# A change to a kernel

A Trainium2 kernel in Tile for eight cores. Each change is traced through the code before it is run; then its result is given, and at the end why.

## The inputs

From the reference program:

~~~python
kernel_name = 'mk_adaln_d1_jaxref_r8_9987db'
~~~

The reference program's inputs, by name, type and shape, before any split over the cores:

~~~text
L0_attn_x: bfloat16 [2, 1024, 128]
L0_attn_w_down_q: bfloat16 [64, 128]
L0_attn_w_down_kv: bfloat16 [64, 128]
L0_attn_w_up_q: bfloat16 [1024, 64]
L0_attn_w_up_k: bfloat16 [1024, 64]
L0_attn_w_up_v: bfloat16 [1024, 64]
L0_attn_w_out: bfloat16 [128, 1024]
L0_attn_ln_scale: bfloat16 [128]
L0_attn_ln_bias: bfloat16 [128]
L0_ffn_gate_w: bfloat16 [128, 8]
L0_ffn_gate_b: bfloat16 [8]
L0_ffn_w1: bfloat16 [8, 128, 512]
L0_ffn_b1: bfloat16 [8, 512]
L0_ffn_w2: bfloat16 [8, 512, 128]
L0_ffn_b2: bfloat16 [8, 128]
L0_c: bfloat16 [2, 128]
L0_wmod: bfloat16 [128, 768]
~~~

## The kernel

This version passes the check below.

~~~python
import numpy as np
import concourse.bass as bass
from concourse import mybir
F32 = mybir.dt.float32
BF = mybir.dt.bfloat16
H16 = mybir.dt.float16
AF = mybir.ActivationFunctionType
OP = mybir.AluOpType
AX = mybir.AxisListType
ALPHA = 0.42
C0 = 30.0
def input_shard_spec():
    return {
        "L0_attn_x": ("core_a", ("core_b", "hbm"), None),
        "L0_c": ("core_a", None),
        "L0_attn_w_up_q": ("hbm", None),
        "L0_attn_w_up_k": ("hbm", None),
        "L0_attn_w_up_v": ("hbm", None),
        "L0_attn_w_out": (None, "hbm"),
    }
def _rope_table():
    inv = 1.0 / 10000.0 ** (np.arange(0, 64, 2, dtype=np.float32) / 64)
    fr = np.outer(np.arange(1024, dtype=np.float32), inv)
    cos = np.concatenate([np.cos(fr), np.cos(fr)], -1)[:, ::2]
    sin = np.concatenate([np.sin(fr), np.sin(fr)], -1)[:, ::2]
    tab = np.zeros((4, 128, 512), np.float16)
    for b in range(4):
        col = np.arange(256)
        tok = 256 * b + 2 * (col % 128) + col // 128
        for p in range(128):
            d = p % 64
            tab[b, p, :256] = cos[tok, d // 2]
            tab[b, p, 256:] = sin[tok, d // 2] * (1.0 if d % 2 else -1.0)
    return tab.reshape(512, 512)
def _consts():
    c = np.zeros((128, 128 + 128 + 32), np.float16)
    c[:, :128] = np.eye(128)
    perm = np.zeros((128, 128))
    for i in range(128):
        perm[i, i ^ 1] = 1
    c[:, 128:256] = perm
    for p in range(128):
        for i in range(4):
            c[p, 256 + i * 8 + 2 * i + p // 64] = 1
    return c
def kernel(tc, ins, outs):
    nc = tc.nc
    out = outs[0]
    tab_d = nc.inline_tensor(_rope_table(), name="rope_tab")
    con_d = nc.inline_tensor(_consts(), name="con_tab")
    groups = [list(range(8))]
    from contextlib import ExitStack
    with ExitStack() as es:
        P = es.enter_context(tc.sbuf_pool(name="persist", bufs=1))
        W = es.enter_context(tc.sbuf_pool(name="work", bufs=3))
        PB = es.enter_context(tc.sbuf_pool(name="pbuf", bufs=4))
        ps = es.enter_context(tc.psum_pool(name="ps", bufs=2))
        po = es.enter_context(tc.psum_pool(name="po", bufs=2))
        pm = es.enter_context(tc.psum_pool(name="pm", bufs=2))
        def T(shape, dt, name):
            return P.tile(shape, dt, name=name)
        X = T([128, 2, 128], BF, "X")
        ccol = T([128, 1], BF, "ccol")
        wmod = T([128, 768], BF, "wmod")
        wd = T([128, 128], BF, "wd")
        con = T([128, 288], H16, "con")
        lnsb = T([128, 2], BF, "lnsb")
        wqk = T([128, 4, 128], BF, "wqk")
        nc.sync.dma_start(out=X[:], in_=ins["L0_attn_x"][:, :, :].rearrange("b (p t) d -> p (b t) d", p=128))
        nc.scalar.dma_start(out=ccol[:], in_=ins["L0_c"][:, :].rearrange("o d -> d o"))
        nc.gpsimd.dma_start(out=wd[0:64, :], in_=ins["L0_attn_w_down_q"][:, :])
        nc.sync.dma_start(out=con[:], in_=con_d[:, :])
        nc.gpsimd.dma_start(out=wd[64:128, :], in_=ins["L0_attn_w_down_kv"][:, :])
        nc.scalar.dma_start(out=wmod[:], in_=ins["L0_wmod"][:, :])
        nc.sync.dma_start(out=wqk[:, :, 0:64], in_=ins["L0_attn_w_up_q"][:, :].rearrange("(n p) c -> p n c", p=128))
        nc.gpsimd.dma_start(out=lnsb[:, 0:1], in_=ins["L0_attn_ln_scale"][:].unsqueeze(1))
        nc.gpsimd.dma_start(out=lnsb[:, 1:2], in_=ins["L0_attn_ln_bias"][:].unsqueeze(1))
        nc.sync.dma_start(out=wqk[:, :, 64:128], in_=ins["L0_attn_w_up_k"][:, :].rearrange("(n p) c -> p n c", p=128))
        nc.scalar.preload_act_table_set("natural_log_exp_and_others")
        pid = nc.partition_id()
        r4 = pid % 4
        blocks = [r4, 3 - (r4 + 2) % 4, (r4 + 2) % 4, 3 - r4]
        slots = [nc.s_assert_within(pid - r4 + b, 0, 7) for b in blocks]
        px = slots[1]
        CS = T([128, 4, 512], H16, "CS")
        for i in range(4):
            nc.sync.dma_start(out=CS[:, i, :], in_=tab_d[bass.ds(blocks[i] * 128, 128), :])
        wv = T([128, 4, 64], BF, "wv")
        wo = T([128, 512], BF, "wo")
        ET = mybir.EngineType
        es.enter_context(tc.manual_schedule(engines={ET.PE, ET.Activation, ET.DVE, ET.Pool}))
        QK = T([128, 8, 1536], H16, "QK")
        CK = T([128, 8, 66], H16, "CK")
        dum = T([128, 512], H16, "dum")
        nc.vector.memset(dum[:], 0.0)
        nc.gpsimd.memset(QK[64:128, :, 256:512], 8.0 * C0 / 63.0)
        nc.gpsimd.memset(CK[:], 1.0)
        nc.gpsimd.memset(QK[64:128, :, 512:768], -1.0)
        nc.vector.memset(QK[64:128, :, 0:256], -1.0)
        eps = T([128, 1], F32, "eps")
        nc.vector.memset(eps[:], 1e-5)
        tiny = T([128, 1], F32, "tiny")
        nc.vector.memset(tiny[:], 1e-18)
        lna = T([128, 1], F32, "lna")
        nc.vector.memset(lna[:], float(np.log(ALPHA / np.sqrt(128.0))))
        idh = con[:, 0:128]
        idb = T([128, 128], BF, "idb")
        pmb = T([128, 128], BF, "pmb")
        sel = T([128, 4, 8], BF, "sel")
        dps = po.tile([128, 512], F32, name="o")
        def warm(n, dst):
            for _ in range(n):
                nc.tensor.matmul(dst, dum[:, 0:128], dum[:], start=True, stop=True)
        warm(8, dps[:])
        def stats(src, nm):
            st = P.tile([128, 2, 6], F32, name=nm + "s")
            mv = P.tile([128, 2, 2], F32, name=nm + "v")
            rs = P.tile([128, 2], F32, name=nm + "r")
            for t in range(2):
                nc.vector.bn_stats(st[:, t, :], src[:, t, :])
            for t in range(2):
                nc.vector.bn_aggr(mv[:, t, :], st[:, t, :])
            nc.scalar.activation(rs[:], mv[:, :, 1], AF.Ln, bias=eps[:])
            nc.scalar.activation(rs[:], rs[:], AF.Exp, scale=-0.5)
            return mv, rs
        sl = T([128, 4], F32, "sl")
        nc.scalar.activation(sl[:, 0:1], ccol[:], AF.Exp, scale=-1.0)
        mv, rs = stats(X, "l1")
        nc.vector.tensor_scalar(sl[:, 1:2], sl[:, 0:1], 1.0, None, OP.add)
        nc.vector.reciprocal(sl[:, 2:3], sl[:, 1:2])
        sbc = T([128, 128], H16, "sbc")
        nc.vector.tensor_scalar(sbc[:], ccol[:].broadcast_to([128, 128]), sl[:, 2:3], None, OP.mult)
        mps = ps.tile([128, 1024], F32, name="s")
        nc.tensor.matmul(mps[:, 0:512], sbc[:], wmod[:, 0:512], start=True, stop=True)
        nc.tensor.matmul(mps[:, 512:768], sbc[:], wmod[:, 512:768], start=True, stop=True)
        warm(2, dps[:])
        MOD = T([128, 6, 128], F32, "MOD")
        a1h = T([128, 128], H16, "a1h")
        sah = T([128, 128], H16, "sah")
        H = T([128, 2, 128], H16, "H")
        z = T([128, 2, 128], H16, "z")
        nc.scalar.activation(a1h[:], mps[:, 128:256], AF.Identity, bias=1.0)
        nc.scalar.copy(sah[:], mps[:, 0:128])
        nc.vector.tensor_copy(idb[:], con[:, 0:128])
        for t in range(2):
            nc.vector.tensor_scalar(z[:, t, :], X[:, t, :], mv[:, t, 0:1], rs[:, t:t + 1], OP.subtract, OP.mult)
        nc.vector.tensor_copy(pmb[:], con[:, 128:256])
        nc.vector.tensor_tensor(z[:], z[:], a1h[:].unsqueeze(1).broadcast_to([128, 2, 128]), OP.mult)
        nc.vector.tensor_tensor(H[:], z[:], sah[:].unsqueeze(1).broadcast_to([128, 2, 128]), OP.add)
        wdp = pm.tile([128, 512], F32, name="m")
        wdpb = wdp[:].bitcast(BF)
        nc.tensor.transpose(wdpb[:, 0:128], wd[:], idb[:])
        wdT = T([128, 128], H16, "wdT")
        nc.scalar.copy(wdT[:], wdpb[:, 0:128])
        lns32 = T([128, 1], F32, "lns32")
        nc.scalar.copy(lns32[:], lnsb[:, 0:1])
        wdTs = T([128, 128], H16, "wdTs")
        nc.scalar.activation(wdTs[:], wdpb[:, 0:128], AF.Copy, scale=lns32[:])
        cbp = pm.tile([128, 512], F32, name="m")
        nc.tensor.matmul(cbp[:, 0:1], wdT[:], lnsb[:, 1:2], start=True, stop=True)
        cbias = T([128, 1], F32, "cbias")
        nc.scalar.copy(cbias[:], cbp[:, 0:1])
        WT = []
        wps = []
        for idm in (idb, pmb):
            pp = pm.tile([128, 512], F32, name="m")
            pb = pp[:].bitcast(BF)
            for i in range(4):
                nc.tensor.transpose(pb[:, i * 128:(i + 1) * 128], wqk[:, i, :], idm[:])
            wps.append(pb)
        WQ, WK, WQs, WKs = (T([128, 512], H16, n) for n in ("WQ", "WK", "WQs", "WKs"))
        nc.gpsimd.memset(WK[0:64, :], 0.0)
        nc.gpsimd.memset(WQ[64:128, :], 0.0)
        nc.gpsimd.memset(WKs[0:64, :], 0.0)
        nc.gpsimd.memset(WQs[64:128, :], 0.0)
        nc.scalar.copy(WK[64:128, :], wps[0][64:128, 0:512])
        warm(6, dps[:])
        mv, rs = stats(H, "l2")
        nc.vector.tensor_copy(sel[:].rearrange("p a b -> p (a b)"), con[:, 256:288])
        n2 = T([128, 2, 128], H16, "n2")
        nc.scalar.copy(WQ[0:64, :], wps[0][0:64, 0:512])
        nc.scalar.copy(WKs[64:128, :], wps[1][64:128, 0:512])
        nc.scalar.copy(WQs[0:64, :], wps[1][0:64, 0:512])
        nc.scalar.copy(MOD[:, 2:6].rearrange("p a b -> p (a b)"), mps[:, 256:768])
        pp = pm.tile([128, 512], F32, name="m")
        pb = pp[:].bitcast(H16)
        for t in range(2):
            nc.vector.tensor_scalar(n2[:, t, :], H[:, t, :], mv[:, t, 0:1], rs[:, t:t + 1], OP.subtract, OP.mult)
            nc.tensor.transpose(pb[:, t * 128:(t + 1) * 128], n2[:, t, :], idh)
        warm(2, dps[:])
        hT = T([128, 256], H16, "hT")
        nc.vector.tensor_copy(hT[:], pb[:, 0:256])
        cT = T([128, 4, 256], H16, "cT")
        pp = pm.tile([128, 512], F32, name="m")
        nc.tensor.matmul(pp[:, 0:256], wdTs[:], hT[:], start=True, stop=True)
        warm(2, dps[:])
        nc.vector.tensor_scalar(cT[:, 0, :], pp[:, 0:256], cbias[:], None, OP.add)
        every = T([128, 8, 256], H16, "every")
        with tc.collective(replica_groups=groups, shared_outs=[every[:]], sems=1) as cc:
            (recv,) = cc.sems
            cc.remote_dma_broadcast_einops(every[:], cT[:, 0, :], remote_sem=recv, repeat="R p f -> S p R f")
            cc.wait_inc(recv, 16, acquire=[every[:]])
        nc.gpsimd.memset(QK[64:128, :, 1024:1536], -1.0)
        nc.gpsimd.memset(QK[64:128, :, 768:1024], 8.0 * C0 / 63.0)
        def ckblock(bs):
            pp = pm.tile([128, 512], F32, name="m")
            pb = pp[:].bitcast(H16)
            n = 2 * len(bs)
            for j in range(n):
                nc.tensor.transpose(pb[:, j * 64:(j + 1) * 64], cT[64:128, bs[j // 2], (j % 2) * 128:(j % 2) * 128 + 128], idh[64:128, 64:128])
            nc.vector.tensor_copy(CK[:, 2 * bs[0]:2 * bs[0] + n, 0:64], pb[:, 0:64 * n].rearrange("p (a b) -> p a b", a=n))
        TT = {}
        def half(i, b, j):
            ws = slice(128 * i, 128 * i + 128)
            if j == 0:
                TT[i, b] = W.tile([128, 2, 512], H16, name="t")
            isq, bb = (j == 1, b) if b < 2 else (False, 2 + j)
            pa = pm.tile([128, 512], F32, name="m")
            for k, w in enumerate((WQ, WQs) if isq else (WK, WKs)):
                nc.tensor.matmul(pa[:, k * 256:(k + 1) * 256], w[:, ws], cT[:, bb, :], start=True, stop=True)
            nc.vector.tensor_tensor(TT[i, b][:, j, :], pa[:], CS[:, bb, :], OP.mult)
        def adds(i, b, pool_add=True):
            t = TT[i, b]
            for hh in (1, 0):
                rr = slice(64 * hh, 64 * hh + 64)
                eng = nc.gpsimd if hh == 1 and pool_add else nc.vector
                eng.tensor_tensor(QK[0:64, 2 * i + hh, 512 * b:512 * b + 512].rearrange("p (a c) -> p a c", a=2), t[rr, :, 0:256], t[rr, :, 256:512], OP.add)
        def half_add(i, b, pool_add=True):
            half(i, b, 1)
            adds(i, b, pool_add)
        def unit(i, b, pool_add=True):
            half(i, b, 0)
            half_add(i, b, pool_add)
        def norm_up(b, W0, w, n):
            sq = W.tile([128, 1024], BF, name="sq")
            for g in range(n):
                pp = ps.tile([128, 1024], F32, name="s")
                m = 4 // n
                for k in range(m):
                    i = m * g + k
                    nc.tensor.matmul(pp[:, k * w:(k + 1) * w], W0[:, 128 * i:128 * i + 128], cT[:, b, 0:w], start=True, stop=True)
                nc.scalar.activation(sq[:, g * m * w:(g + 1) * m * w], pp[:, 0:m * w], AF.Square)
            return sq
        def norm_sel(sq, dst, w):
            for i in range(4):
                nc.tensor.matmul(dst, sel[:, i, :], sq[:, i * w:(i + 1) * w], start=(i == 0), stop=(i == 3), skip_group_check=True)
        kss = T([8, 1], F32, "kss")
        def mrow(b, src):
            lr = W.tile([8, 256], F32, name="lr")
            nc.scalar.activation(lr[:], src, AF.Ln, bias=tiny[0:8], scale=kss[:])
            mr = W.tile([8, 256], H16, name="mr")
            nc.scalar.activation(mr[:], lr[:], AF.Exp, scale=0.5, bias=lna[0:8])
            nc.sync.dma_start(out=QK[64:65, :, 512 * b + 256:512 * b + 512], in_=mr[:])
        nk = po.tile([128, 512], F32, name="o")
        nq = po.tile([128, 512], F32, name="o")
        sk = norm_up(0, WK, 128, 1)
        sq = norm_up(0, WQ, 256, 2)
        half(0, 0, 0)
        half(0, 0, 1)
        norm_sel(sk, nk[0:8, 0:128], 128)
        nc.vector.tensor_reduce(kss[:], nk[0:8, 0:128], AX.X, OP.add)
        norm_sel(sq, nq[0:8, 0:256], 256)
        mrow(0, nq[0:8, 0:256])
        adds(0, 0, False)
        def gathered(j):
            nc.vector.tensor_copy(cT[:, j, :], every[:, bass.ds(slots[j], 1), :].rearrange("p o f -> p (o f)"))
        WVO = T([128, 4, 136], H16, "WVO")
        woT = T([128, 4, 136], H16, "woT")
        def wo_t():
            pp = pm.tile([128, 512], F32, name="m")
            pb = pp[:].bitcast(BF)
            for i in range(4):
                nc.tensor.transpose(pb[:, i * 128:(i + 1) * 128], wo[:, i * 128:(i + 1) * 128], idb[:])
            nc.vector.tensor_copy(woT[:, :, 0:128], pb[:, 0:512].rearrange("p (a b) -> p a b", a=4))
        def wo_g():
            pp = pm.tile([128, 512], F32, name="m")
            for i in range(4):
                nc.tensor.matmul(pp[:, i * 8:(i + 1) * 8], wo[:, i * 128:(i + 1) * 128], gag[:], start=True, stop=True)
            nc.vector.tensor_copy(woT[:, :, 128:136], pp[:, 0:32].rearrange("p (a b) -> p a b", a=4))
        def wvo(g, hh):
            rr = slice(hh * 64, hh * 64 + 64)
            pp = pm.tile([128, 512], F32, name="m")
            for k in range(2):
                i = 2 * g + k
                nc.tensor.matmul(pp[rr, k * 136:(k + 1) * 136], wv[rr, i, :], woT[rr, i, :], start=True, stop=True)
            pv3 = pp[rr, 0:272].rearrange("p (a b) -> p a b", a=2)
            nc.vector.tensor_tensor(WVO[rr, 2 * g:2 * g + 2, 0:128], pv3[:, :, 0:128], G["ga"][rr].unsqueeze(1).broadcast_to([64, 2, 128]), OP.mult)
            nc.vector.tensor_copy(WVO[rr, 2 * g:2 * g + 2, 128:136], pv3[:, :, 128:136])
        gw = T([128, 8], BF, "gw")
        gbt = T([128, 8], BF, "gbt")
        w1 = T([128, 8, 512], BF, "w1")
        w2 = T([128, 8, 512], BF, "w2")
        b1n = T([8, 512], BF, "b1n")
        b2 = T([8, 128], BF, "b2")
        def moe_loads():
            nc.gpsimd.tensor_copy(gw[0:1, 0:1], every[0:1, 0, 0:1])
            nc.gpsimd.tensor_copy(gbt[0:1, 0:1], every[0:1, 0, 0:1])
            nc.gpsimd.tensor_copy(b1n[0:1, 0:1], every[0:1, 0, 0:1])
            nc.gpsimd.tensor_copy(b2[0:1, 0:1], every[0:1, 0, 0:1])
            for t in (w1, w2):
                nc.gpsimd.tensor_copy(t[0:1, :, 0:1].rearrange("p e o -> p (e o)"), every[0:1, 0, 0:8])
            nc.sync.dma_start(out=wv[:], in_=ins["L0_attn_w_up_v"][:, :].rearrange("(n p) c -> p n c", p=128))
            nc.sync.dma_start(out=wo[:], in_=ins["L0_attn_w_out"][:, :])
            nc.sync.dma_start(out=gw[:], in_=ins["L0_ffn_gate_w"][:, :])
            nc.sync.dma_start(out=gbt[:], in_=ins["L0_ffn_gate_b"][:].partition_broadcast(128))
            nc.sync.dma_start(out=b1n[:], in_=ins["L0_ffn_b1"][:, :])
            nc.sync.dma_start(out=b2[:], in_=ins["L0_ffn_b2"][:, :])
            for e in range(0, 8, 2):
                nc.sync.dma_start(out=w1[:, e:e + 2, :], in_=ins["L0_ffn_w1"][e:e + 2, :, :].rearrange("e d h -> d e h"))
                nc.sync.dma_start(out=w2[:, e:e + 2, :], in_=ins["L0_ffn_w2"][e:e + 2, :, :].rearrange("e (p c) d -> p e (c d)", p=128))
        cb1 = T([128, 128], F32, "cb1")
        G = {}
        id32 = T([128, 128], F32, "id32")
        b1f = T([128, 8, 4], F32, "b1f")
        io = T([128, 8], F32, "io")
        def late_consts():
            for j, nm in ((2, "ga"), (5, "gb")):
                g = T([128, 128], F32, nm)
                s = T([128, 128], F32, nm + "s")
                G[nm] = g
                nc.gpsimd.tensor_scalar(s[:], MOD[:, j], 0.0, None, OP.is_ge)
                nc.gpsimd.tensor_scalar(s[:], s[:], 2.0, -1.0, OP.mult, OP.add)
                nc.gpsimd.tensor_tensor(g[:], MOD[:, j], s[:], OP.mult)
                nc.gpsimd.tensor_scalar(g[:], g[:], 0.25, None, OP.max)
                nc.gpsimd.tensor_tensor(g[:], g[:], s[:], OP.mult)
            nc.gpsimd.tensor_scalar(cb1[:], MOD[:, 4], 1.0, None, OP.add)
            nc.gpsimd.tensor_copy(id32[:], con[:, 0:128])
            nc.gpsimd.iota(io[:], pattern=[[1, 8]], base=1, channel_multiplier=0, allow_small_or_imprecise_dtypes=True)
            nc.gpsimd.tensor_tensor(gH[:], H[:], G["ga"][:].unsqueeze(1).broadcast_to([128, 2, 128]), OP.mult)
            nc.gpsimd.tensor_tensor(gH[:], gH[:], X[:], OP.add)
        def late_consts2():
            for e in range(8):
                nc.gpsimd.tensor_tensor(w2g[:, e, :].rearrange("p (c d) -> p c d", c=4), w2[:, e, :].rearrange("p (c d) -> p c d", c=4), G["gb"][:].unsqueeze(1).broadcast_to([128, 4, 128]), OP.mult)
            nc.gpsimd.tensor_tensor(b2g[:], b2[:], G["gb"][0:8, :], OP.mult)
        gH = T([128, 2, 128], F32, "gH")
        w2g = T([128, 8, 512], H16, "w2g")
        b2g = T([8, 128], H16, "b2g")
        one = T([128, 128], F32, "one")
        nc.gpsimd.memset(one[:], 1.0)
        gwc = T([128, 8], F32, "gwc")
        gag = T([128, 8], H16, "gag")
        csum = T([128, 8], F32, "csum")
        lcon = T([128, 8], F32, "lcon")
        sbb = T([128, 128], F32, "sbb")
        gw32 = T([128, 8], F32, "gw32")
        def gate_cols():
            pp = pm.tile([128, 512], F32, name="m")
            for k, j in enumerate((2, 3, 4)):
                nc.tensor.matmul(pp[:, k:k + 1], wmod[:, j * 128:(j + 1) * 128], sbc[:, 0:1], start=True, stop=True)
            col = T([128, 4], F32, "col")
            nc.vector.tensor_copy(col[:, 0:3], pp[:, 0:3])
            nc.vector.tensor_scalar(col[:, 3:4], col[:, 0:1], 0.0, None, OP.is_ge)
            nc.vector.tensor_scalar(col[:, 3:4], col[:, 3:4], 2.0, -1.0, OP.mult, OP.add)
            nc.vector.tensor_tensor(col[:, 0:1], col[:, 0:1], col[:, 3:4], OP.mult)
            nc.vector.scalar_tensor_tensor(col[:, 0:1], col[:, 0:1], 0.25, col[:, 3:4], OP.max, OP.mult)
            nc.vector.tensor_scalar(col[:, 2:3], col[:, 2:3], 1.0, None, OP.add)
            nc.vector.tensor_scalar(gwc[:], gw[:], col[:, 2:3], None, OP.mult)
            nc.vector.tensor_scalar(gag[:], gwc[:], col[:, 0:1], None, OP.mult)
            nc.vector.tensor_copy(sbb[:], col[:, 1:2].broadcast_to([128, 128]))
            nc.vector.tensor_copy(gw32[:], gw[:])
        def gate_sums():
            pp = pm.tile([128, 512], F32, name="m")
            nc.tensor.matmul(pp[:, 0:8], one[:], gwc[:], start=True, stop=True)
            nc.tensor.matmul(pp[:, 8:16], sbb[:], gw32[:], start=True, stop=True)
            nc.vector.tensor_copy(csum[:], pp[:, 0:8])
            nc.vector.tensor_tensor(lcon[:], pp[:, 8:16], gbt[:], OP.add)
        def b1_cols():
            pp = pm.tile([128, 512], F32, name="m")
            pb = pp[:].bitcast(BF)
            for k in range(4):
                nc.tensor.transpose(pb[:, k * 8:(k + 1) * 8], b1n[:, k:512:4], idb[0:8, 0:8])
            nc.vector.tensor_copy(b1f[:], pb[:, 0:32].rearrange("p (k e) -> p e k", k=4))
        RI = T([128, 2, 4, 4], F32, "RI")
        OT = T([128, 2, 4, 256], H16, "OT")
        mine = T([128, 256], H16, "mine")
        every2 = T([128, 8, 256], H16, "every2")
        koff = [0, 128, 512, 640, 1024, 1152, 1280, 1408]
        KT = {"A": [(0, 0), (0, 1), (1, 0), (1, 1)], "B": [(0, 2), (0, 3), (1, 2), (1, 3)],
              "C": [(0, 4), (0, 5), (0, 6), (0, 7)], "D": [(1, 4), (1, 5), (1, 6), (1, 7)]}
        steps = []
        for hq, i in ((0, 0), (1, 0), (0, 1), (1, 1), (1, 2), (1, 3), (0, 2), (0, 3)):
            steps += [(hq, i, c) for c in "ABCD"]
        PT = {}
        SP = {}
        OA = {}
        def score(n):
            half, i, c = steps[n]
            sp = ps.tile([128, 1024], F32, name="s")
            q = 512 * half + 256
            for j, (hh, kt) in enumerate(KT[c]):
                h = 2 * i + hh
                nc.tensor.matmul(sp[:, j * 256:(j + 1) * 256], QK[:, h, koff[kt]:koff[kt] + 128], QK[:, h, q:q + 256], start=True, stop=True)
            pt = PB.tile([128, 1024], BF, name="pt")
            nc.scalar.activation(pt[:], sp[:], AF.Exp, scale=0.125)
            PT[steps[n]] = pt
        def pvs(half, i, c):
            if c == "A":
                OA[half, i] = po.tile([128, 512], F32, name="o")
            oa = OA[half, i]
            pt = PT[half, i, c]
            for j, (hh, kt) in enumerate(KT[c]):
                for t in range(2):
                    g = 2 * t + hh
                    nc.tensor.matmul(oa[:, g * 65:(g + 1) * 65], pt[:, j * 256 + t * 128:j * 256 + t * 128 + 128], CK[:, kt, 0:65], start=(c == "A" and j == 0 and t == 0), stop=(kt == 7), skip_group_check=True)
        ON = {}
        def pv(n):
            half, i, c = steps[n]
            pvs(half, i, c)
            if c == "D":
                ov = OA[half, i][:, 0:260].rearrange("p (g c) -> p g c", g=4)
                nc.vector.reciprocal(RI[:, half, i, :], ov[:, :, 64])
                on = W.tile([128, 256], H16, name="on")
                nc.vector.tensor_tensor(on[:].rearrange("p (g c) -> p g c", g=4), ov[:, :, 0:64], RI[:, half, i, :].unsqueeze(2).broadcast_to([128, 4, 64]), OP.mult)
                ON[half, i] = on
        def otrans(half, i):
            pp = pm.tile([128, 512], F32, name="m")
            pb = pp[:].bitcast(H16)
            for t in range(2):
                nc.tensor.transpose(pb[:, t * 128:(t + 1) * 128], ON[half, i][:, t * 128:(t + 1) * 128], idh)
            nc.vector.tensor_copy(OT[:, half, i, :], pb[:, 0:256])
        ACC = {}
        def proj(half, iss):
            if iss[0] == 0:
                ACC[half] = pm.tile([128, 512], F32, name="m") if half == 1 else po.tile([128, 512], F32, name="o")
            for i in iss:
                for t in range(2):
                    w = 136 if half == 0 else 128
                    nc.tensor.matmul(ACC[half][:, t * w:(t + 1) * w], OT[:, half, i, t * 128:(t + 1) * 128], WVO[:, i, 0:w], start=(i == 0 and t == 0), stop=(i == 3), skip_group_check=True)
        def send():
            nc.vector.tensor_copy(mine[:], ACC[1][:, 0:256])
            with tc.collective(replica_groups=groups, shared_outs=[every2[:]], sems=1) as cc:
                (recv,) = cc.sems
                cc.remote_dma_broadcast_einops(every2[:], mine[:], remote_sem=recv, repeat="R p f -> S p R f")
                cc.wait_inc(recv, 16, acquire=[every2[:]])
        pre = T([128, 2, 128], F32, "pre")
        preT = T([128, 256], F32, "preT")
        preL = T([128, 2, 8], F32, "preL")
        def residual():
            nc.vector.tensor_tensor(pre[:].rearrange("p t d -> p (t d)"), gH[:].rearrange("p t d -> p (t d)"), every2[:, bass.ds(px, 1), :].rearrange("p o f -> p (o f)"), OP.add)
        def residual_t():
            pp = pm.tile([128, 512], F32, name="m")
            for t in range(2):
                nc.tensor.transpose(pp[:, t * 128:(t + 1) * 128], pre[:, t, :], id32[:])
            nc.scalar.copy(preT[:], pp[:, 0:256])
        def residual_l():
            pp = ps.tile([128, 1024], F32, name="s")
            for t in range(2):
                nc.tensor.matmul(pp[:, t * 8:(t + 1) * 8], preT[:, t * 128:(t + 1) * 128], gwc[:], start=True, stop=True)
            nc.scalar.copy(preL[:].rearrange("p t e -> p (t e)"), pp[:, 0:16])
        ix = {s: n for n, s in enumerate(steps)}
        fill = {}
        def at(n, f, *a):
            fill.setdefault(n, []).append((f, a))
        hu = [(i, b, j) for i in (1, 2, 3) for b in range(3) for j in range(2)]
        for n, (i, b, j) in enumerate(hu):
            at(n, (half, half_add)[j], i, b, *((j,) if j == 0 else (n > 1,)))
        at(4, moe_loads)
        at(18, gate_cols)
        at(19, wo_t)
        at(20, late_consts2)
        at(28, gate_sums)
        for hf_ in range(2):
            for i in range(4):
                if (hf_, i) != (0, 3):
                    at(ix[hf_, i, "D"] + 2, otrans, hf_, i)
        at(21, wo_g)
        for k in range(4):
            at(22 + k, wvo, k // 2, k % 2)
        e = ix[1, 3, "D"] + 4
        at(e, proj, 1, [0, 1, 2, 3])
        at(e, send)
        at(ix[0, 2, "D"] + 3, proj, 0, [0, 1, 2])
        at(ix[0, 2, "D"] + 3, b1_cols)
        N = len(steps)
        at(N - 1, residual)
        for j in (1, 2, 3):
            gathered(j)
        warm(1, nk[:])
        half(0, 1, 0)
        half(0, 1, 1)
        warm(1, nq[:])
        sp = norm_up(1, WQ, 256, 2)
        adds(0, 1, False)
        half(0, 2, 0)
        half(0, 2, 1)
        adds(0, 2, False)
        warm(1, nq[:])
        score(0)
        norm_sel(sp, nk[0:8, 0:256], 256)
        mrow(1, nk[0:8, 0:256])
        score(1)
        ckblock([0, 1, 2, 3])
        late_consts()
        for n in range(N):
            if n + 2 < N:
                score(n + 2)
            pv(n)
            for f, a in fill.get(n, []):
                f(*a)
        otrans(0, 3)
        residual_t()
        proj(0, [3])
        residual_l()
        acc = ACC[0]
        dps = ps.tile([128, 1024], F32, name="s")
        warm(10, dps[:, 0:512])
        a3 = acc[:, 0:272].rearrange("p (t d) -> p t d", t=2)
        x2 = T([128, 2, 128], F32, "x2")
        nc.vector.tensor_tensor(x2[:], a3[:, :, 0:128], pre[:], OP.add)
        mv, rs = stats(x2, "l3")
        raw = T([128, 2, 8], F32, "raw")
        nc.vector.tensor_tensor(raw[:], a3[:, :, 128:136], preL[:], OP.add)
        nmr = T([128, 2], F32, "nmr")
        L = T([128, 2, 8], F32, "L")
        for t in range(2):
            nc.vector.scalar_tensor_tensor(raw[:, t, :], csum[:], mv[:, t, 0:1], raw[:, t, :], OP.mult, OP.subtract)
        nc.vector.scalar_tensor_tensor(nmr[:], mv[:, :, 0], -1.0, rs[:], OP.mult, OP.mult)
        nrs = T([128, 2], F32, "nrs")
        nc.vector.tensor_scalar(nrs[:], rs[:], -1.0, None, OP.mult)
        for t in range(2):
            nc.vector.scalar_tensor_tensor(L[:, t, :], raw[:, t, :], nrs[:, t:t + 1], lcon[:], OP.mult, OP.add)
        hf = T([128, 2, 128], H16, "hf")
        srt = T([128, 2, 8], F32, "srt")
        for t in range(2):
            nc.vector.max(srt[:, t, :], L[:, t, :])
        nv = T([128, 2], F32, "nv")
        nc.vector.tensor_scalar(nv[:], srt[:, :, 0], -1.0, None, OP.mult)
        E = T([128, 2, 8], F32, "E")
        sm = T([128, 2], F32, "sm")
        c = T([128, 2, 8], F32, "c")
        for t in range(2):
            nc.scalar.activation(hf[:, t, :], x2[:, t, :], AF.Identity, scale=rs[:, t:t + 1], bias=nmr[:, t:t + 1])
            nc.gpsimd.tensor_tensor(hf[:, t, :], hf[:, t, :], cb1[:], OP.mult)
            nc.gpsimd.tensor_tensor(hf[:, t, :], hf[:, t, :], MOD[:, 3], OP.add)
        for t in range(2):
            nc.scalar.activation(E[:, t, :], L[:, t, :], AF.Exp, bias=nv[:, t:t + 1], accum_out=sm[:, t:t + 1])
            nc.vector.scalar_tensor_tensor(c[:, t, :], L[:, t, :], srt[:, t, 1:2], io[:], OP.is_ge, OP.mult)
        nc.vector.scalar_tensor_tensor(c[:], E[:], 0.0, c[:], OP.is_gt, OP.mult)
        rm = T([128, 2], F32, "rm")
        nc.vector.tensor_reduce(rm[:], c[:], AX.X, OP.max)
        oh = T([128, 2, 8], F32, "oh")
        ws = T([128, 2], F32, "ws")
        we = T([128, 2, 8], F32, "we")
        nc.vector.reciprocal(sm[:], sm[:])
        for t in range(2):
            nc.vector.scalar_tensor_tensor(we[:, t, :], io[:], rm[:, t:t + 1], E[:, t, :], OP.is_equal, OP.mult, accum_out=ws[:, t:t + 1])
        xs = T([128, 2, 128], H16, "xs")
        for t in range(2):
            nc.vector.tensor_scalar(xs[:, t, :], hf[:, t, :], ws[:, t:t + 1], sm[:, t:t + 1], OP.mult, OP.mult)
        tp = pm.tile([128, 512], F32, name="m")
        tpb = tp[:].bitcast(H16)
        for t in range(2):
            nc.tensor.transpose(tpb[:, t * 128:(t + 1) * 128], xs[:, t, :], idh)
        xsT = T([128, 256], H16, "xsT")
        nc.vector.tensor_copy(xsT[:], tpb[:, 0:256])
        ohs = T([128, 2, 8], BF, "ohs")
        for t in range(2):
            nc.vector.tensor_scalar(oh[:, t, :], io[:], rm[:, t:t + 1], None, OP.is_equal)
        nc.vector.tensor_copy(ohs[:], oh[:])
        tq = pm.tile([128, 512], F32, name="m")
        tpc = tq[:].bitcast(BF)
        for t in range(2):
            nc.tensor.transpose(tpc[0:8, t * 128:(t + 1) * 128], ohs[:, t, :], idb[:])
        mT = T([8, 256], BF, "mT")
        nc.scalar.copy(mT[:], tpc[0:8, 0:256])
        ya = T([128, 2, 128], F32, "ya")
        hds = []
        def up(e):
            hd = []
            for g in range(2):
                hp = pm.tile([128, 512], F32, name="m") if g == 0 else ps.tile([128, 1024], F32, name="s")
                h = PB.tile([128, 512], BF, name=f"hd{g}")
                for k in range(2):
                    kk = 2 * g + k
                    nc.tensor.matmul(hp[:, k * 256:(k + 1) * 256], w1[:, e, kk:512:4], xsT[:], start=True, stop=True)
                for k in range(2):
                    kk = 2 * g + k
                    cs = slice(k * 256, k * 256 + 256)
                    if g == 0 or e % 3 == 1:
                        nc.scalar.activation(h[:, cs], hp[:, cs], AF.Relu, bias=b1f[:, e, kk:kk + 1])
                    else:
                        nc.vector.tensor_scalar(h[:, cs], hp[:, cs], b1f[:, e, kk:kk + 1], 0.0, OP.add, OP.max)
                hd.append(h)
            hds.append(hd)
        fin = T([128, 256], BF, "fin")
        def down(e):
            hd = hds[e]
            yp = po.tile([128, 512], F32, name="o")
            for t in range(2):
                for k in range(4):
                    nc.tensor.matmul(yp[:, t * 128:(t + 1) * 128], hd[k // 2][:, (k % 2) * 256 + t * 128:(k % 2) * 256 + t * 128 + 128], w2g[:, e, k * 128:(k + 1) * 128], start=(k == 0), stop=(k == 3))
            for t in range(2):
                dst = fin[:, t * 128:(t + 1) * 128] if e == 7 else ya[:, t, :]
                nc.vector.scalar_tensor_tensor(dst, yp[:, t * 128:(t + 1) * 128], oh[:, t, e:e + 1], ya[:, t, :], OP.mult, OP.add)
        up(0)
        yb = pm.tile([128, 512], F32, name="m")
        for t in range(2):
            nc.tensor.matmul(yb[:, t * 128:(t + 1) * 128], mT[:, t * 128:(t + 1) * 128], b2g[:], start=True, stop=True)
        nc.vector.tensor_tensor(ya[:], yb[:, 0:256].rearrange("p (t d) -> p t d", t=2), x2[:], OP.add)
        up(1)
        for e in range(8):
            if e < 6:
                up(e + 2)
            down(e)
        allf = T([128, 8, 256], BF, "allf")
        with tc.collective(replica_groups=groups, shared_outs=[allf[:]], sems=1) as cc:
            (recv,) = cc.sems
            cc.remote_dma_broadcast_einops(allf[:], fin[:], remote_sem=recv, repeat="R p f -> S p R f")
            cc.wait_inc(recv, 16, acquire=[allf[:]])
        nc.sync.dma_start(out=out[:, :, :].rearrange("b s d -> (b s) d").rearrange("(r p t) d -> p r (t d)", r=8, p=128), in_=allf[:])
~~~

## The check

Each version is built for the chip and then run in the instruction-level simulator with its race detector on. The run must end, and the outputs must be finite and agree with the reference within bounds. A version can fail by a data race, a semaphore race, a deadlock, NaN or inf, wrong values, a read of memory that it has not written, or a refusal by the build. The simulator fills memory that was never written with NaN and refuses most reads of bytes that still belong to an earlier tile. Tile gives a tile its slot at its first write; tiles of one tag take their slots in the order in which the code first writes them, while other ready work may be reordered; a deadlock over slots is found when the kernel is built.

## Change 1, to the kernel above

~~~diff
--- before.py
+++ after.py
@@ -7,8 +7,10 @@
 AF = mybir.ActivationFunctionType
 OP = mybir.AluOpType
 AX = mybir.AxisListType
-ALPHA = 0.42
-C0 = 30.0
+ALPHA = 0.45
+C0 = 20.0
+R_LO = float(np.exp(-80.0))
+R_HI = float(np.exp(70.0))
 def input_shard_spec():
     return {
         "L0_attn_x": ("core_a", ("core_b", "hbm"), None),
@@ -46,6 +48,7 @@
 def kernel(tc, ins, outs):
     nc = tc.nc
     out = outs[0]
+    I32 = mybir.dt.int32
     tab_d = nc.inline_tensor(_rope_table(), name="rope_tab")
     con_d = nc.inline_tensor(_consts(), name="con_tab")
     groups = [list(range(8))]
@@ -54,6 +57,7 @@
         P = es.enter_context(tc.sbuf_pool(name="persist", bufs=1))
         W = es.enter_context(tc.sbuf_pool(name="work", bufs=3))
         PB = es.enter_context(tc.sbuf_pool(name="pbuf", bufs=4))
+        XB = es.enter_context(tc.sbuf_pool(name="xbuf", bufs=2))
         ps = es.enter_context(tc.psum_pool(name="ps", bufs=2))
         po = es.enter_context(tc.psum_pool(name="po", bufs=2))
         pm = es.enter_context(tc.psum_pool(name="pm", bufs=2))
@@ -432,6 +436,57 @@
                 (recv,) = cc.sems
                 cc.remote_dma_broadcast_einops(every2[:], mine[:], remote_sem=recv, repeat="R p f -> S p R f")
                 cc.wait_inc(recv, 16, acquire=[every2[:]])
+        cnt = T([128, 2], F32, "cnt")
+        fi = T([1, 2], I32, "fi")
+        def count(half):
+            r = RI[:, half].rearrange("p i g -> p (i g)")
+            a = W.tile([128, 16], F32, name="fa")
+            b = W.tile([128, 16], F32, name="fb")
+            nc.vector.tensor_scalar(a[:], r, R_LO, None, OP.is_lt)
+            nc.vector.scalar_tensor_tensor(b[:], r, R_HI, a[:], OP.is_gt, OP.add, accum_out=cnt[:, half:half + 1])
+        def total(half):
+            pp = pm.tile([128, 512], F32, name="m")
+            nc.tensor.matmul(pp[0:1, 0:1], cnt[:, half:half + 1], one[:, 0:1], start=True, stop=True)
+            nc.vector.tensor_copy(fi[0:1, half:half + 1], pp[0:1, 0:1])
+        def flag(half):
+            return nc.values_load(fi[0:1, half:half + 1], engines=(ET.PE, ET.Activation, ET.DVE), min_val=0, max_val=4096)
+        def exact(half):
+            for i in range(4):
+                on = XB.tile([128, 256], H16, name="xon")
+                for hh in range(2):
+                    h = 2 * i + hh
+                    for t in range(2):
+                        q = QK[0:64, h, 512 * half + 256 + 128 * t:512 * half + 384 + 128 * t]
+                        mx = XB.tile([128, 4], F32, name="xmx")
+                        pt = XB.tile([128, 1024], BF, name="xpt")
+                        sps = [pm.tile([128, 512], F32, name="m") for _ in range(2)]
+                        nc.tensor.matmul(sps[0][:, 0:256], q, QK[0:64, h, 0:256], start=True, stop=True)
+                        nc.tensor.matmul(sps[0][:, 256:512], q, QK[0:64, h, 512:768], start=True, stop=True)
+                        nc.tensor.matmul(sps[1][:], q, QK[0:64, h, 1024:1536], start=True, stop=True)
+                        for k in range(2):
+                            nc.vector.tensor_reduce(mx[:, k:k + 1], sps[k][:], AX.X, OP.max)
+                        nc.vector.tensor_tensor(mx[:, 2:3], mx[:, 0:1], mx[:, 1:2], OP.max)
+                        nc.vector.tensor_scalar(mx[:, 3:4], mx[:, 2:3], -0.125, None, OP.mult)
+                        for k in range(2):
+                            nc.scalar.activation(pt[:, k * 512:(k + 1) * 512], sps[k][:], AF.Exp, scale=0.125, bias=mx[:, 3:4])
+                        pp = pm.tile([128, 512], F32, name="m")
+                        pb = pp[:].bitcast(BF)
+                        for kt in range(8):
+                            nc.tensor.transpose(pb[:, kt * 128:(kt + 1) * 128], pt[:, kt * 128:(kt + 1) * 128], idb[:])
+                        pq = XB.tile([128, 1024], BF, name="xpq")
+                        nc.vector.tensor_copy(pq[:], pb[:, 0:1024])
+                        oa = pm.tile([128, 512], F32, name="m")
+                        for kt in range(8):
+                            nc.tensor.matmul(oa[:, 0:65], pq[:, kt * 128:(kt + 1) * 128], CK[:, kt, 0:65], start=(kt == 0), stop=(kt == 7))
+                        ri = XB.tile([128, 1], F32, name="xri")
+                        nc.vector.reciprocal(ri[:], oa[:, 64:65])
+                        g = 2 * t + hh
+                        nc.vector.tensor_scalar(on[:, g * 64:(g + 1) * 64], oa[:, 0:64], ri[:], None, OP.mult)
+                ON[half, i] = on
+                otrans(half, i)
+        def guard():
+            with tc.If(flag(1) > 0, preferred_fallthrough_block=False):
+                exact(1)
         pre = T([128, 2, 128], F32, "pre")
         preT = T([128, 256], F32, "preT")
         preL = T([128, 2, 8], F32, "preL")
@@ -467,6 +522,9 @@
         for k in range(4):
             at(22 + k, wvo, k // 2, k % 2)
         e = ix[1, 3, "D"] + 4
+        at(e - 3, count, 1)
+        at(e - 2, total, 1)
+        at(e, guard)
         at(e, proj, 1, [0, 1, 2, 3])
         at(e, send)
         at(ix[0, 2, "D"] + 3, proj, 0, [0, 1, 2])
@@ -497,111 +555,120 @@
             pv(n)
             for f, a in fill.get(n, []):
                 f(*a)
+        fin = T([128, 256], BF, "fin")
+        def tail(acc, sfx):
+            residual_l()
+            dps = ps.tile([128, 1024], F32, name="s")
+            if not sfx:
+                warm(10, dps[:, 0:512])
+            a3 = acc[:, 0:272].rearrange("p (t d) -> p t d", t=2)
+            x2 = T([128, 2, 128], F32, "x2" + sfx)
+            nc.vector.tensor_tensor(x2[:], a3[:, :, 0:128], pre[:], OP.add)
+            mv, rs = stats(x2, "l3" + sfx)
+            raw = T([128, 2, 8], F32, "raw" + sfx)
+            nc.vector.tensor_tensor(raw[:], a3[:, :, 128:136], preL[:], OP.add)
+            nmr = T([128, 2], F32, "nmr" + sfx)
+            L = T([128, 2, 8], F32, "L" + sfx)
+            for t in range(2):
+                nc.vector.scalar_tensor_tensor(raw[:, t, :], csum[:], mv[:, t, 0:1], raw[:, t, :], OP.mult, OP.subtract)
+            nc.vector.scalar_tensor_tensor(nmr[:], mv[:, :, 0], -1.0, rs[:], OP.mult, OP.mult)
+            nrs = T([128, 2], F32, "nrs" + sfx)
+            nc.vector.tensor_scalar(nrs[:], rs[:], -1.0, None, OP.mult)
+            for t in range(2):
+                nc.vector.scalar_tensor_tensor(L[:, t, :], raw[:, t, :], nrs[:, t:t + 1], lcon[:], OP.mult, OP.add)
+            hf = T([128, 2, 128], H16, "hf" + sfx)
+            srt = T([128, 2, 8], F32, "srt" + sfx)
+            for t in range(2):
+                nc.vector.max(srt[:, t, :], L[:, t, :])
+            nv = T([128, 2], F32, "nv" + sfx)
+            nc.vector.tensor_scalar(nv[:], srt[:, :, 0], -1.0, None, OP.mult)
+            E = T([128, 2, 8], F32, "E" + sfx)
+            sm = T([128, 2], F32, "sm" + sfx)
+            c = T([128, 2, 8], F32, "c" + sfx)
+            for t in range(2):
+                nc.scalar.activation(hf[:, t, :], x2[:, t, :], AF.Identity, scale=rs[:, t:t + 1], bias=nmr[:, t:t + 1])
+                (nc.vector if sfx else nc.gpsimd).tensor_tensor(hf[:, t, :], hf[:, t, :], cb1[:], OP.mult)
+                (nc.vector if sfx else nc.gpsimd).tensor_tensor(hf[:, t, :], hf[:, t, :], MOD[:, 3], OP.add)
+            for t in range(2):
+                nc.scalar.activation(E[:, t, :], L[:, t, :], AF.Exp, bias=nv[:, t:t + 1], accum_out=sm[:, t:t + 1])
+                nc.vector.scalar_tensor_tensor(c[:, t, :], L[:, t, :], srt[:, t, 1:2], io[:], OP.is_ge, OP.mult)
+            nc.vector.scalar_tensor_tensor(c[:], E[:], 0.0, c[:], OP.is_gt, OP.mult)
+            rm = T([128, 2], F32, "rm" + sfx)
+            nc.vector.tensor_reduce(rm[:], c[:], AX.X, OP.max)
+            oh = T([128, 2, 8], F32, "oh" + sfx)
+            ws = T([128, 2], F32, "ws" + sfx)
+            we = T([128, 2, 8], F32, "we" + sfx)
+            nc.vector.reciprocal(sm[:], sm[:])
+            for t in range(2):
+                nc.vector.scalar_tensor_tensor(we[:, t, :], io[:], rm[:, t:t + 1], E[:, t, :], OP.is_equal, OP.mult, accum_out=ws[:, t:t + 1])
+            xs = T([128, 2, 128], H16, "xs" + sfx)
+            for t in range(2):
+                nc.vector.tensor_scalar(xs[:, t, :], hf[:, t, :], ws[:, t:t + 1], sm[:, t:t + 1], OP.mult, OP.mult)
+            tp = pm.tile([128, 512], F32, name="m")
+            tpb = tp[:].bitcast(H16)
+            for t in range(2):
+                nc.tensor.transpose(tpb[:, t * 128:(t + 1) * 128], xs[:, t, :], idh)
+            xsT = T([128, 256], H16, "xsT" + sfx)
+            nc.vector.tensor_copy(xsT[:], tpb[:, 0:256])
+            ohs = T([128, 2, 8], BF, "ohs" + sfx)
+            for t in range(2):
+                nc.vector.tensor_scalar(oh[:, t, :], io[:], rm[:, t:t + 1], None, OP.is_equal)
+            nc.vector.tensor_copy(ohs[:], oh[:])
+            tq = pm.tile([128, 512], F32, name="m")
+            tpc = tq[:].bitcast(BF)
+            for t in range(2):
+                nc.tensor.transpose(tpc[0:8, t * 128:(t + 1) * 128], ohs[:, t, :], idb[:])
+            mT = T([8, 256], BF, "mT" + sfx)
+            nc.scalar.copy(mT[:], tpc[0:8, 0:256])
+            ya = T([128, 2, 128], F32, "ya" + sfx)
+            if not sfx:
+                count(0)
+                total(0)
+            hds = []
+            def up(e):
+                hd = []
+                for g in range(2):
+                    hp = pm.tile([128, 512], F32, name="m") if g == 0 else ps.tile([128, 1024], F32, name="s")
+                    h = PB.tile([128, 512], BF, name=f"hd{g}")
+                    for k in range(2):
+                        kk = 2 * g + k
+                        nc.tensor.matmul(hp[:, k * 256:(k + 1) * 256], w1[:, e, kk:512:4], xsT[:], start=True, stop=True)
+                    for k in range(2):
+                        kk = 2 * g + k
+                        cs = slice(k * 256, k * 256 + 256)
+                        if g == 0 or e % 3 == 1:
+                            nc.scalar.activation(h[:, cs], hp[:, cs], AF.Relu, bias=b1f[:, e, kk:kk + 1])
+                        else:
+                            nc.vector.tensor_scalar(h[:, cs], hp[:, cs], b1f[:, e, kk:kk + 1], 0.0, OP.add, OP.max)
+                    hd.append(h)
+                hds.append(hd)
+            def down(e):
+                hd = hds[e]
+                yp = po.tile([128, 512], F32, name="o")
+                for t in range(2):
+                    for k in range(4):
+                        nc.tensor.matmul(yp[:, t * 128:(t + 1) * 128], hd[k // 2][:, (k % 2) * 256 + t * 128:(k % 2) * 256 + t * 128 + 128], w2g[:, e, k * 128:(k + 1) * 128], start=(k == 0), stop=(k == 3))
+                for t in range(2):
+                    dst = fin[:, t * 128:(t + 1) * 128] if e == 7 else ya[:, t, :]
+                    nc.vector.scalar_tensor_tensor(dst, yp[:, t * 128:(t + 1) * 128], oh[:, t, e:e + 1], ya[:, t, :], OP.mult, OP.add)
+            up(0)
+            yb = pm.tile([128, 512], F32, name="m")
+            for t in range(2):
+                nc.tensor.matmul(yb[:, t * 128:(t + 1) * 128], mT[:, t * 128:(t + 1) * 128], b2g[:], start=True, stop=True)
+            nc.vector.tensor_tensor(ya[:], yb[:, 0:256].rearrange("p (t d) -> p t d", t=2), x2[:], OP.add)
+            up(1)
+            for e in range(8):
+                if e < 6:
+                    up(e + 2)
+                down(e)
         otrans(0, 3)
         residual_t()
         proj(0, [3])
-        residual_l()
-        acc = ACC[0]
-        dps = ps.tile([128, 1024], F32, name="s")
-        warm(10, dps[:, 0:512])
-        a3 = acc[:, 0:272].rearrange("p (t d) -> p t d", t=2)
-        x2 = T([128, 2, 128], F32, "x2")
-        nc.vector.tensor_tensor(x2[:], a3[:, :, 0:128], pre[:], OP.add)
-        mv, rs = stats(x2, "l3")
-        raw = T([128, 2, 8], F32, "raw")
-        nc.vector.tensor_tensor(raw[:], a3[:, :, 128:136], preL[:], OP.add)
-        nmr = T([128, 2], F32, "nmr")
-        L = T([128, 2, 8], F32, "L")
-        for t in range(2):
-            nc.vector.scalar_tensor_tensor(raw[:, t, :], csum[:], mv[:, t, 0:1], raw[:, t, :], OP.mult, OP.subtract)
-        nc.vector.scalar_tensor_tensor(nmr[:], mv[:, :, 0], -1.0, rs[:], OP.mult, OP.mult)
-        nrs = T([128, 2], F32, "nrs")
-        nc.vector.tensor_scalar(nrs[:], rs[:], -1.0, None, OP.mult)
-        for t in range(2):
-            nc.vector.scalar_tensor_tensor(L[:, t, :], raw[:, t, :], nrs[:, t:t + 1], lcon[:], OP.mult, OP.add)
-        hf = T([128, 2, 128], H16, "hf")
-        srt = T([128, 2, 8], F32, "srt")
-        for t in range(2):
-            nc.vector.max(srt[:, t, :], L[:, t, :])
-        nv = T([128, 2], F32, "nv")
-        nc.vector.tensor_scalar(nv[:], srt[:, :, 0], -1.0, None, OP.mult)
-        E = T([128, 2, 8], F32, "E")
-        sm = T([128, 2], F32, "sm")
-        c = T([128, 2, 8], F32, "c")
-        for t in range(2):
-            nc.scalar.activation(hf[:, t, :], x2[:, t, :], AF.Identity, scale=rs[:, t:t + 1], bias=nmr[:, t:t + 1])
-            nc.gpsimd.tensor_tensor(hf[:, t, :], hf[:, t, :], cb1[:], OP.mult)
-            nc.gpsimd.tensor_tensor(hf[:, t, :], hf[:, t, :], MOD[:, 3], OP.add)
-        for t in range(2):
-            nc.scalar.activation(E[:, t, :], L[:, t, :], AF.Exp, bias=nv[:, t:t + 1], accum_out=sm[:, t:t + 1])
-            nc.vector.scalar_tensor_tensor(c[:, t, :], L[:, t, :], srt[:, t, 1:2], io[:], OP.is_ge, OP.mult)
-        nc.vector.scalar_tensor_tensor(c[:], E[:], 0.0, c[:], OP.is_gt, OP.mult)
-        rm = T([128, 2], F32, "rm")
-        nc.vector.tensor_reduce(rm[:], c[:], AX.X, OP.max)
-        oh = T([128, 2, 8], F32, "oh")
-        ws = T([128, 2], F32, "ws")
-        we = T([128, 2, 8], F32, "we")
-        nc.vector.reciprocal(sm[:], sm[:])
-        for t in range(2):
-            nc.vector.scalar_tensor_tensor(we[:, t, :], io[:], rm[:, t:t + 1], E[:, t, :], OP.is_equal, OP.mult, accum_out=ws[:, t:t + 1])
-        xs = T([128, 2, 128], H16, "xs")
-        for t in range(2):
-            nc.vector.tensor_scalar(xs[:, t, :], hf[:, t, :], ws[:, t:t + 1], sm[:, t:t + 1], OP.mult, OP.mult)
-        tp = pm.tile([128, 512], F32, name="m")
-        tpb = tp[:].bitcast(H16)
-        for t in range(2):
-            nc.tensor.transpose(tpb[:, t * 128:(t + 1) * 128], xs[:, t, :], idh)
-        xsT = T([128, 256], H16, "xsT")
-        nc.vector.tensor_copy(xsT[:], tpb[:, 0:256])
-        ohs = T([128, 2, 8], BF, "ohs")
-        for t in range(2):
-            nc.vector.tensor_scalar(oh[:, t, :], io[:], rm[:, t:t + 1], None, OP.is_equal)
-        nc.vector.tensor_copy(ohs[:], oh[:])
-        tq = pm.tile([128, 512], F32, name="m")
-        tpc = tq[:].bitcast(BF)
-        for t in range(2):
-            nc.tensor.transpose(tpc[0:8, t * 128:(t + 1) * 128], ohs[:, t, :], idb[:])
-        mT = T([8, 256], BF, "mT")
-        nc.scalar.copy(mT[:], tpc[0:8, 0:256])
-        ya = T([128, 2, 128], F32, "ya")
-        hds = []
-        def up(e):
-            hd = []
-            for g in range(2):
-                hp = pm.tile([128, 512], F32, name="m") if g == 0 else ps.tile([128, 1024], F32, name="s")
-                h = PB.tile([128, 512], BF, name=f"hd{g}")
-                for k in range(2):
-                    kk = 2 * g + k
-                    nc.tensor.matmul(hp[:, k * 256:(k + 1) * 256], w1[:, e, kk:512:4], xsT[:], start=True, stop=True)
-                for k in range(2):
-                    kk = 2 * g + k
-                    cs = slice(k * 256, k * 256 + 256)
-                    if g == 0 or e % 3 == 1:
-                        nc.scalar.activation(h[:, cs], hp[:, cs], AF.Relu, bias=b1f[:, e, kk:kk + 1])
-                    else:
-                        nc.vector.tensor_scalar(h[:, cs], hp[:, cs], b1f[:, e, kk:kk + 1], 0.0, OP.add, OP.max)
-                hd.append(h)
-            hds.append(hd)
-        fin = T([128, 256], BF, "fin")
-        def down(e):
-            hd = hds[e]
-            yp = po.tile([128, 512], F32, name="o")
-            for t in range(2):
-                for k in range(4):
-                    nc.tensor.matmul(yp[:, t * 128:(t + 1) * 128], hd[k // 2][:, (k % 2) * 256 + t * 128:(k % 2) * 256 + t * 128 + 128], w2g[:, e, k * 128:(k + 1) * 128], start=(k == 0), stop=(k == 3))
-            for t in range(2):
-                dst = fin[:, t * 128:(t + 1) * 128] if e == 7 else ya[:, t, :]
-                nc.vector.scalar_tensor_tensor(dst, yp[:, t * 128:(t + 1) * 128], oh[:, t, e:e + 1], ya[:, t, :], OP.mult, OP.add)
-        up(0)
-        yb = pm.tile([128, 512], F32, name="m")
-        for t in range(2):
-            nc.tensor.matmul(yb[:, t * 128:(t + 1) * 128], mT[:, t * 128:(t + 1) * 128], b2g[:], start=True, stop=True)
-        nc.vector.tensor_tensor(ya[:], yb[:, 0:256].rearrange("p (t d) -> p t d", t=2), x2[:], OP.add)
-        up(1)
-        for e in range(8):
-            if e < 6:
-                up(e + 2)
-            down(e)
+        tail(ACC[0], "")
+        with tc.If(flag(0) > 0, preferred_fallthrough_block=False):
+            exact(0)
+            proj(0, [0, 1, 2, 3])
+            tail(ACC[0], "x")
         allf = T([128, 8, 256], BF, "allf")
         with tc.collective(replica_groups=groups, shared_outs=[allf[:]], sems=1) as cc:
             (recv,) = cc.sems
~~~

### Trace

1. Hunks in diff order.
 - `ALPHA` 0.42 to 0.45, `C0` 30 to 20; `R_LO`, `R_HI` added.
 - `I32` alias.
 - Pool `XB`, 2 bufs (tags xon, xmx, xpt, xpq, xri).
 - `cnt`, `fi`, `count`, `total`, `flag`, `exact`, `guard`: they touch RI, W tags fa/fb, tag m in PSUM, QK, CK, ON, OT.
 - `at(e - 3, count, 1)`, `at(e - 2, total, 1)`, `at(e, guard)`.
 - The code after the loop moves into `tail(acc, sfx)`; `fin` is hoisted; `count(0)` and `total(0)` are added; a second `If` repeats half 0 and the tail.

2. Constants. Rows 64:128 of the query columns hold 8·C0/63 = 160/63 = 2.54, and row 64 is overwritten by `mr`. Key rows hold -1. The product is -(63·2.54 + mr), which scaled by 0.125 gives -20 - mr/8. The offset is the same for every key of one query, so fp16 rounding of 2.54 cancels in the product of `ov` and `RI`. Could exp overflow? Every exponent rises by 10 from C0 and falls by 0.0375·|q|·rms|k|/8 from ALPHA. fp32 and bf16 hold up to about e^88. The inputs are not printed, but a 10-unit rise from an offset of 30 stays inside that range unless the passing exponents already reached about 78. A residual numeric risk, small.

3. Order of the count. `steps` puts (1,3,D) at index 23, so e = 27. `count` runs at 24, after `pv(23)` writes `RI[:, 1, 3, :]`; the other three groups were written at 7, 15 and 19. The source `RI[:, half]` rearranges to 16 contiguous columns. `a` is fully written before `b` reads it. e^-80 = 1.8e-35 is a normal fp32 number and e^70 = 2.5e30 is finite. A sum that overflowed gives RI = 0, which is below R_LO and is counted. Each entry adds at most 1, so the total is at most 2048, under `max_val=4096`.

4. `total(1)` at 25: stationary `cnt[:, 1:2]` is [128,1] F32, moving `one[:, 0:1]` is F32; output is `pp[0:1, 0:1]`. `one` was memset by Pool before the loop. DVE copies PSUM F32 to int32 SBUF, and `fi` is written in that column before `values_load` reads it. Column 0 is not read until `total(0)`. The load names PE, Activation and DVE. Does the guarded code use any other engine? `exact` has tensor, vector and scalar ops only; `otrans` is tensor and vector. The engine set covers it.

5. Tag m inside `exact`, 2 slots. Trip (i=0, hh=0, t=0): sps[0] and sps[1] take both slots. DVE reads the maxima, and ACT reads sps[0] and sps[1]. `pp` is first written by the first transpose of `pt`, after the ACT read of sps[0]; it takes that slot. `oa` is first written after the `pq` copy, with sps[1] already free. The next trip's sps[0] waits for `pp` (read by the pq copy), and sps[1] waits for `oa` (read by reciprocal and scale). The last trip is (3,1,1), and `otrans` takes one more slot per i. Is an outer m tile held across the first `If`? Before guard at 27, users at 25 and 26 are wvo, otrans(1,3), total, all evacuated in their own call; `ACC[1]` in tag m is first written by `proj(1, ...)`, listed after guard. No cycle.

6. Sizes and indices in `exact`. `pb` is BF view of 512 F32: 1024 elements, 2 KiB, exactly one bank; transposes fill 8·128. The sps halves are 256+256 and 512 columns, one bank each. Key columns 0:256, 512:768, 1024:1536 match `koff` order, so `CK[:, kt, 0:65]` lines up with `pt[:, kt*128:...]`. Query columns for half 1 are 768:896 and 896:1024, as in `score`. CK column 64 is 1.0 from the memset, so `oa[:, 64:65]` is the sum. Two `start=True` matmuls in sps[0] clear bits, not data, as the Trainium skill says of PSUM; each column range gets one matmul, so nothing needs to accumulate. Rows 0:64 of both operands exclude the shift rows, and the row maximum replaces them.

7. Reads after the first `If`. `proj(1, [0,1,2,3])` reads `OT[:, 1]`: written by the normal path at steps 9, 17, 21 and 25 and possibly rewritten inside. Either branch leaves defined bytes. `mine` and the broadcast come after, outside the branch, so every core sends once whatever its flag is. No collective sits inside an `If`, so no core can wait for a send that another core's flag skips.

8. `tail(ACC[0], "")`. The call follows `otrans(0, 3)`, `residual_t()` and `proj(0, [3])`, and starts with `residual_l()`: the old order. Names keep their old form when sfx is empty. `fin` is hoisted and `down(7)` still writes both column halves. Added there: `count(0)` after `RI[:, 0]` is complete (pv(31)), and `total(0)` takes tag m after tp and tq. tp is read by the xsT copy, tq by the mT copy, so slots free up without a later dependency. Then `up(0)` takes m, and yb takes m, each evacuated promptly. Closed by those copies.

9. Second `If`. `exact(0)` rewrites `OT[:, 0]`; the earlier reads in `proj(0, ...)` precede it. `proj(0, [0,1,2,3])` allocates a fresh o tile because `iss[0] == 0`; the first tail's yp tiles are consumed by DVE, so two o slots are available. Python evaluates `ACC[0]` at the call, after proj, so the new accumulator is used. `residual_l` rewrites `preL` from `preT`, still persistent. The engines: hf uses `nc.vector` when sfx is set, and the remaining ops are PE, ACT, DVE. No Pool or DMA instruction remains in the block, matching the engines of `flag`.

10. Is the unwritten `dps` in the "x" tail a stall? `ps.tile` is called and `warm` is skipped. A slot is given at first write, so it takes none and nothing reads it. How the builder releases a tile that has no access is not printed; a small build risk.

11. Space. PSUM stays ps 4 banks, po 2, pm 2, since no new PSUM tag appears. SBUF adds XB, about 2·(512+2048+2048) plus small tiles, and about 5 KB of "x" tiles. The persistent large tiles (QK 24576, w1, w2, w2g 8192 each, every, every2, allf 4096 each and the rest) are far under the roughly 208 KiB usable.

12. Dynamic values across the branch. `px` is made before both branches and read by `residual` at step 31, outside them; its definition precedes either path. Is ordering lost when a branch is not taken? Tile schedules the instructions of a conditional as one unit, and no semaphore is handled by hand in it.

13. Weighing. No certain fault appears. The riskiest new access is the register load of `fi` on three engines guarding rewrites of OT and `fin`; it closes through `nc.vector.tensor_copy(fi[0:1, half:half + 1], pp[0:1, 0:1])` before the load, and through a block body confined to those engines. The remaining risk is the builder's treatment of the branch inside a manual schedule and the numeric range. The forecast is a pass.

Verdict before the run: it passes the check (chance of passing: 75 in 100).

### Result

The version passed the check.

## Why change 1 passed

A near version deadlocked:

~~~text
concourse.bass_interp.DeadlockException: Deadlock detected!
Tile pt_1228 (needed by I-1219, BassTileConditionalBlock from kernel.py::483) is waiting for a slot of tag 'pt' (without tag= or offset=, a tile's tag is its name) of pool 'pbuf' (bufs=4); only 2 of that tag's slots are held (by pt_1179, pt_1194), but this control-flow block can't start until as many are free as its body uses.
If the tiles on a line above must be live at the same time, raise bufs= for their tag or give some of them another tag.
Core 0, ins I-1753, InstMatmult from kernel.py::431 deadlocked waiting for instruction I-1352, InstTensorCopy from kernel.py::423 to complete in instruction I-1753
[cut]
~~~

From that version to this one (the hunks that bear on the fault; one other is left out):

~~~diff
--- before.py
+++ after.py
@@ -58,4 +58,5 @@
         W = es.enter_context(tc.sbuf_pool(name="work", bufs=3))
         PB = es.enter_context(tc.sbuf_pool(name="pbuf", bufs=4))
+        XB = es.enter_context(tc.sbuf_pool(name="xbuf", bufs=2))
         ps = es.enter_context(tc.psum_pool(name="ps", bufs=2))
         po = es.enter_context(tc.psum_pool(name="po", bufs=2))
@@ -452,27 +453,31 @@
         def exact(half):
             for i in range(4):
-                on = W.tile([128, 256], H16, name="on")
+                on = XB.tile([128, 256], H16, name="xon")
                 for hh in range(2):
                     h = 2 * i + hh
                     for t in range(2):
-                        sp = ps.tile([128, 1024], F32, name="s")
-                        q = 512 * half + 256 + 128 * t
-                        for o, k, w in ((0, 0, 256), (256, 512, 256), (512, 1024, 512)):
-                            nc.tensor.matmul(sp[:, o:o + w], QK[0:64, h, q:q + 128], QK[0:64, h, k:k + w], start=True, stop=True)
-                        mx = W.tile([128, 2], F32, name="mx")
-                        nc.vector.tensor_reduce(mx[:, 0:1], sp[:], AX.X, OP.max)
-                        nc.vector.tensor_scalar(mx[:, 1:2], mx[:, 0:1], -0.125, None, OP.mult)
-                        pt = PB.tile([128, 1024], BF, name="pt")
-                        nc.scalar.activation(pt[:], sp[:], AF.Exp, scale=0.125, bias=mx[:, 1:2])
+                        q = QK[0:64, h, 512 * half + 256 + 128 * t:512 * half + 384 + 128 * t]
+                        mx = XB.tile([128, 4], F32, name="xmx")
+                        pt = XB.tile([128, 1024], BF, name="xpt")
+                        sps = [pm.tile([128, 512], F32, name="m") for _ in range(2)]
+                        nc.tensor.matmul(sps[0][:, 0:256], q, QK[0:64, h, 0:256], start=True, stop=True)
+                        nc.tensor.matmul(sps[0][:, 256:512], q, QK[0:64, h, 512:768], start=True, stop=True)
+                        nc.tensor.matmul(sps[1][:], q, QK[0:64, h, 1024:1536], start=True, stop=True)
+                        for k in range(2):
+                            nc.vector.tensor_reduce(mx[:, k:k + 1], sps[k][:], AX.X, OP.max)
+                        nc.vector.tensor_tensor(mx[:, 2:3], mx[:, 0:1], mx[:, 1:2], OP.max)
+                        nc.vector.tensor_scalar(mx[:, 3:4], mx[:, 2:3], -0.125, None, OP.mult)
+                        for k in range(2):
+                            nc.scalar.activation(pt[:, k * 512:(k + 1) * 512], sps[k][:], AF.Exp, scale=0.125, bias=mx[:, 3:4])
                         pp = pm.tile([128, 512], F32, name="m")
                         pb = pp[:].bitcast(BF)
                         for kt in range(8):
                             nc.tensor.transpose(pb[:, kt * 128:(kt + 1) * 128], pt[:, kt * 128:(kt + 1) * 128], idb[:])
-                        pq = PB.tile([128, 1024], BF, name="pt")
+                        pq = XB.tile([128, 1024], BF, name="xpq")
                         nc.vector.tensor_copy(pq[:], pb[:, 0:1024])
-                        oa = po.tile([128, 512], F32, name="o")
+                        oa = pm.tile([128, 512], F32, name="m")
                         for kt in range(8):
                             nc.tensor.matmul(oa[:, 0:65], pq[:, kt * 128:(kt + 1) * 128], CK[:, kt, 0:65], start=(kt == 0), stop=(kt == 7))
-                        ri = W.tile([128, 1], F32, name="ri")
+                        ri = XB.tile([128, 1], F32, name="xri")
                         nc.vector.reciprocal(ri[:], oa[:, 64:65])
                         g = 2 * t + hh
~~~

The riskiest place is slot demand of the two conditional bodies. The near version's message gives the rule: a control-flow block "can't start until as many are free as its body uses". There `exact` took `pt` and `pq` both under the name "pt" in `PB`, whose 4 slots `score` also uses, plus "s" in `ps`, "o" in `po` and "on" in `W`. At `at(e, guard)`, n = 27, `score(n + 2)` has already filled `pt` tiles for steps 28 and 29, read only by later `pv` calls. The message shows exactly 2 held, and the block waiting; those later reads are queued after the block, and no other `pt` tile is still unread at n = 27, so the two held tiles are these and cannot come free before the block starts.

The passing version renames: `pt = XB.tile([128, 1024], BF, name="xpt")`, `name="xpq"`, `name="xon"`, and the score and output PSUM tiles move to `pm`. At step 27 `pm` holds nothing live: `ACC[1]` is allocated by `proj` after `guard`. `exact` no longer touches `po`; `ACC[0]`, which `proj(0, [0, 1, 2])` takes there, is first written at step 30, after `guard`. `ON[0, 2]`, written by `pv(27)` and read by `otrans` at step 29, still holds an "on" slot of `W`, a tag that `exact` no longer uses. The second `If` does use "s", "o" and `PB`'s hd tags, but no earlier holder is read or written after the block. `tail(ACC[0], "x")` also keeps Pool out with `(nc.vector if sfx else nc.gpsimd)`; no message shows what that edit prevents.

On a chip. No chip run of this version is shown, and a pass in the simulator leaves that open.

The trace in hindsight. The forecast was right, but the trace did not know the rule that a block needs its slots free at entry. For the first block step 5 still made the check that matters: m is the only tag its body shares with code outside `exact`, and no outer m tile is held across it. For the second block step 9 asked only about "o", not about "s" or the hd tags.

Step 9, "the first tail's yp tiles are consumed by DVE, so two o slots are available", holds.

Step 11's "about 2·(512+2048+2048)" recounts correctly to 9216 bytes. Step 2's input range rested on unprinted inputs, step 10's untouched `dps` on unseen builder behaviour; the result settles both for this check. Step 12's ordering claim was an assumption.

Step 2 has one false number: `ALPHA` rises by 0.03, so the exponent falls by 0.03·|q|·rms|k|/8, not 0.0375·|q|·rms|k|/8. Its conclusion does not rest on that figure.

To carry over. When a Tile conditional is inserted into a software-pipelined loop, list for each tag its body uses the tiles already written but read only after the block, and check that the remaining slots cover what the body needs at entry.
